# A change to a kernel

A Trainium2 kernel in raw Bass. Each change is traced through the code before it is run; then its result is given, and at the end why.

## The inputs

From the reference program:

~~~python
kernel_name = 'mk_decoder_preln_d1_seqx_r4_ac97d9'
~~~

The reference program's inputs, by name, type and shape:

~~~text
x: float32 [4, 512, 256]
ctx_1024: float32 [4, 512, 256]
mask_Bx1xSxS2_if1: int32 [4, 1, 512, 512]
L0_attn_ln_scale: float32 [256]
L0_attn_ln_bias: float32 [256]
L0_attn_w_qkv: float32 [256, 768]
L0_attn_w_proj: float32 [256, 256]
L0_attn_b_proj: float32 [256]
L0_xattn_Wq: float32 [256, 256]
L0_xattn_bq: float32 [256]
L0_xattn_Wk: float32 [256, 256]
L0_xattn_bk: float32 [256]
L0_xattn_Wv: float32 [256, 256]
L0_xattn_bv: float32 [256]
L0_xattn_Wo: float32 [256, 256]
L0_xattn_bo: float32 [256]
L0_ffn_gate_W: float32 [256, 8]
L0_ffn_mlp_W1: float32 [4, 256, 1024]
L0_ffn_mlp_b1: float32 [4, 1024]
L0_ffn_mlp_W2: float32 [4, 1024, 256]
L0_ffn_mlp_b2: float32 [4, 256]
L0_ffn_kan_ln_g0: float32 [4, 256]
L0_ffn_kan_ln_b0: float32 [4, 256]
L0_ffn_kan_sl_W0: float32 [4, 2048, 512]
L0_ffn_kan_sl_b0: float32 [4, 512]
L0_ffn_kan_ln_g1: float32 [4, 512]
L0_ffn_kan_ln_b1: float32 [4, 512]
L0_ffn_kan_sl_W1: float32 [4, 4096, 256]
L0_ffn_kan_sl_b1: float32 [4, 256]
~~~

## The kernel

This version passes the check below. Parts that the changes do not touch are left out, as marked.

~~~python
from contextlib import ExitStack
import numpy as np
import concourse.bass as bass
from concourse import mybir
F32 = mybir.dt.float32
F32R = mybir.dt.float32r
BF16 = mybir.dt.bfloat16
I32 = mybir.dt.int32
U32 = mybir.dt.uint32
ALU = mybir.AluOpType
ACT = mybir.ActivationFunctionType
AX_X = mybir.AxisListType.X
P = 128
B, S, D = 4, 512, 256
TT = S // P
NT = B * TT
KC = D // P
H, HD = 16, 16
HP = H // 2
HG = H // 4
GP = HP // HG
PAD = 32
EPS = 1e-5
MASKED = -2.0 ** 60
SCORE_SCALE = 1.0 / float(np.sqrt(HD))
class Count:
    def __init__(self, eng, sem, base=0):
        self.eng, self.sem, self.base, self.n = eng, sem, base, 0
    def link(self, ins):
        self.n += 1
        ins.then_inc(self.sem, 1)
    def settle(self):
        self.eng.wait_ge(self.sem, self.base + self.n)
    def __call__(self, ins):
        self.link(ins)
        self.settle()
def inverse_deviation(settled, moments, variance, inverse, guess, bits):
    dve = settled.eng
    settled(dve.tensor_scalar(variance, moments, EPS, None, ALU.add))
    settled(dve.tensor_scalar(bits.bitcast(I32), variance.bitcast(I32), 1, None, ALU.logical_shift_right))
    settled(dve.tensor_scalar(inverse.bitcast(I32), bits.bitcast(I32), -1.0, float(0x5F3759DF), ALU.mult, ALU.add))
    for _ in range(3):
        settled(dve.tensor_tensor(guess, inverse, inverse, ALU.mult))
        settled(dve.tensor_tensor(guess, guess, variance, ALU.mult))
        settled(dve.tensor_scalar(guess, guess, -0.5, 1.5, ALU.mult, ALU.add))
        settled(dve.tensor_tensor(inverse, inverse, guess, ALU.mult))
def attention(nc, cross, X, psum, const, dram, load_constants=None, prepare_constants=None, store=None):
    k = "x" if cross else "s"
    SRC = 2 if cross else 1
    UNITS = 8
    SCORES = 4 * TT
    SCORES_IN = (3, 3, 3, 3, 2, 2, 0, 0)
    SPLIT_AT = (1, 2, 3, 7)
    TILES = H * TT
    SPLITS = SRC * KC + 2 * KC
    LN = 1 if cross else 2
    NORM_STEPS = TT * LN - 1
    S_BANK, C_BANK, ITEM_BANK, O_BANK = 0, 2, 5, 7
    def items(g, first=False, last=False):
        units = [([], []) for _ in range(UNITS)]
        def put(u, *item, late=False):
            units[u][late].append(item)
        ahead, group = divmod(g + 2, HG)
        if not (last and ahead):
            for i, (at_k, at_q) in enumerate(((2, 3), (5, 6)) if g == 2 else ((0, 1), (2, 5))):
# ... lines 66 to 72 stand in the diff
            if cross:
                put(2, "MT", 0, TT - 1, late=True)
            put(6, "OUT", -1, 0)
            put(7, "OUT", -1, 1, late=True)
        if g == 1 and not last:
            if cross:
                put(1, "T", 1, 0, late=True)
                put(4, "T", 1, 1, late=True)
            put(5, "T", 1, SRC * KC - 2, late=True)
            put(6, "T", 1, SRC * KC - 1)
        if g == 2 and not last:
            put(0, "K", 1, 0)
            put(1, "Q", 1, 0)
            put(4, "V", 1, 0, late=True)
            put(5, "V", 1, 1, late=True)
        if g == 3 and not last:
            put(6, "K", 1, 1)
            put(7, "Q", 1, 1, late=True)
            if cross:
                for t in range(TT - 1):
                    put(2 * t + 2, "MT", 1, t, late=True)
        return units
    prologue = [("T", 0, i) for i in range(SRC * KC)]
    for c in range(KC):
        prologue += [("K", 0, c), ("Q", 0, c)]
        prologue += [(kind, 0, GP * c + i) for i in range(GP) for kind in ("KD", "QD")]
    SCORES_FROM = prologue.index(("QD", 0, GP - 1)) + 1
    prologue += [("V", 0, i) for i in range(2)]
    if cross:
        prologue += [("MT", 0, t) for t in range(TT)]
    prologue += [("M", 0, 0)]
    count = lambda units: sum(len(early + late) for early, late in units)
    END = [("N", 0, HG - 1), ("OUT", 0, 0), ("OUT", 0, 1)]
    IN_FIRST = len(prologue) + count(items(0, first=True))
    IN_ROUND = sum(count(items(g)) for g in range(HG))
    assert IN_ROUND % 2 == 0
    SPLIT_OF = {("T", i): i for i in range(SRC * KC)}
    SPLIT_OF.update({(kind, c): SRC * KC + 2 * c + i for c in range(KC) for i, kind in enumerate(("K", "Q"))})
    with ExitStack() as ctx:
        def sb(name, shape, dt=F32):
            return ctx.enter_context(nc.sbuf_tensor(f"{k}_{name}", shape, dt))
        def sem(name):
            return ctx.enter_context(nc.semaphore(f"{k}_{name}"))
        wq, wk, wv = ([sb(f"{n}_{part}", [P, KC, D], F32R) for part in "hl"] for n in ("wq", "wk", "wv"))
        wo_h, wo_l = sb("wo_h", [P, HG, D], F32R), sb("wo_l", [P, HG, D], F32R)
        bias_out = sb("bias_out", [P, D])
        stats = const["x_stats"] if cross else sb("stats", [P, NT, 6])
        moments = sb("moments", [P, LN, NT, 2])
        inverse, work = sb("inverse", [P, LN, NT]), sb("work", [P, 3, NT])
        Z = sb("Z", [P, TT, D])
        full = sb("full", [P, 2, S])
        source_h, source_l = sb("source_h", [P, SRC, KC, S], F32R), sb("source_l", [P, SRC, KC, S], F32R)
        base_h, base_l = sb("base_h", [P, KC, 2, S], F32R), sb("base_l", [P, KC, 2, S], F32R)
        KT, V, max_cols = const["KT"], const["V"], const["max_cols"]
        QT = sb("QT", [P, HP, S], F32R)
        V_next = Z
        neg_max = sb("neg_max", [P, 2, TT, 4])
        probsT = sb("probsT", [P, 2, 4, S])
        OT = sb("OT", [P, 2, S])
        inv_rows = sb("inv_rows", [P, S])
        OT_h, OT_l = sb("OT_h", [P, HG, S], F32R), sb("OT_l", [P, HG, S], F32R)
        weights_in, wo_in, small_in = sem("weights_in"), sem("wo_in"), sem("small_in")
        w_high, w_low, const_in = sem("w_high"), sem("w_low"), const["in"]
        if cross:
            bias_scaled = sem("bias_scaled")
        else:
            x_in, x_rest_in, cleared, marked = sem("x_in"), sem("x_rest_in"), sem("cleared"), sem("marked")
        new_stats = sem("new_stats")
        stats_steps = []
        item_ready, item_read = sem("item_ready"), [sem("item_read_0"), sem("item_read_1")]
        stats_step, ln_step, max_step, z_ready = sem("stats_step"), sem("ln_step"), sem("max_step"), sem("z_ready")
        residual_step, low_ready, v_placed = sem("residual_step"), sem("low_ready"), sem("v_placed")
        scores_ready, max_ready, max_split = sem("scores_ready"), sem("max_ready"), sem("max_split")
        scoresT_ready, probs_ready, inverted = sem("scoresT_ready"), sem("probs_ready"), sem("inverted")
        av_ready, o_out, norm_step = sem("av_ready"), sem("o_out"), sem("norm_step")
        if cross:
            CTX = sb("CTX", [P, TT, D])
            mask = sb("mask", [P, TT, S], I32)
            mask_bias, mask_biasT = sb("mask_bias", [P, TT, S], BF16), sb("mask_biasT", [P, TT, S], BF16)
            bias_kq = sb("bias_kq", [P, KC, 2])
# ... lines 153 to 275 left out
        def wait_read(eng, at):
            eng.wait_ge(item_read[at[1] % 2], at[0] * (IN_ROUND // 2) + at[1] // 2 + 1)
        with nc.Block() as block:
# ... lines 279 to 287 left out
                @block.sync
                def _(sp):
                    load(sp)
                    ctx_rows = dram["ctx"].rearrange("(b t p) d -> b p t d", b=B, p=P)
                    mask_rows = dram["mask"].rearrange("b (t p) s -> b p t s", p=P)
                    with sp.Fori(1, B) as b:
                        sp.wait_ge(low_ready, b * SPLITS - SPLITS + KC)
                        sp.dma_start(CTX[:], ctx_rows[bass.ds(b, 1)].rearrange("o p t d -> (o p) t d")
                                     ).then_inc(ctx_in, 16)
                        sp.wait_ge(mask_ready, b * TT)
                        sp.dma_start(mask[:], mask_rows[bass.ds(b, 1)].rearrange("o p t s -> (o p) t s")
                                     ).then_inc(mask_in, 16)
            @block.gpsimd
            def _(pool):
                def add_residual(b):
                    tiles = bias_out[:].unsqueeze(1).to_broadcast([P, TT, D])
                    pool.wait_ge(z_ready, b + 1)
                    pool.sem_inc(const["pool_waited"], 1)
                    Xb = X[:, bass.ds(b * TT, TT), :]
                    if cross:
                        pool.tensor_tensor(Xb, Xb, tiles, ALU.add).then_inc(residual_step, 1)
                    else:
                        pool.tensor_tensor(Xb, Xb, X1[:], ALU.add).then_inc(residual_step, 1)
                        pool.wait_ge(residual_step, b * 2 + 1)
                        pool.sem_inc(const["pool_waited"], 1)
                        pool.tensor_tensor(Xb, Xb, tiles, ALU.add).then_inc(residual_step, 1)
                def low_part(item, b, n):
                    kind, _, i = item
                    s = SPLIT_OF[kind, i]
                    if kind == "T":
                        hi, lo = (x[:, i // KC, i % KC, :] for x in (source_h, source_l))
                    else:
                        hi, lo = (x[:, i, "KQ".index(kind), :] for x in (base_h, base_l))
                    wait_read(pool, n)
                    pool.tensor_tensor(lo, full[:, s % 2, :], hi.bitcast(F32), ALU.subtract).then_inc(low_ready, 1)
                def place_values(b, g):
                    at = V_next[:].rearrange("p t (h d) -> p t h d", h=H)
                    pool.sem_inc(const["pool_waited"], 1)
                    pool.tensor_copy(V[:, :, 4 * g:4 * g + 4, 0:HD], at[:, :, 4 * g:4 * g + 4, :]).then_inc(v_placed, 1)
                def convert_mask(b, t):
                    pool.sem_inc(const["pool_waited"], 1)
                    pool.tensor_scalar(mask_bias[:, t, :], mask[:, t, :], 0.0, MASKED,
                                       ALU.is_equal, ALU.mult).then_inc(mask_ready, 1)
                def split_weighted(b, g, n):
                    at = b * (2 * HG) + 2 * g + 2
                    o = OT[:, g % 2, :]
                    wait_read(pool, n)
                    pool.sem_inc(const["pool_waited"], 1)
                    pool.tensor_scalar(OT_h[:, g, :], o, 1.0, 0.0, ALU.mult, ALU.add).then_inc(norm_step, 1)
                    pool.wait_ge(norm_step, at + 1)
                    pool.tensor_tensor(OT_l[:, g, :], o, OT_h[:, g, :].bitcast(F32), ALU.subtract).then_inc(norm_step, 1)
                def prepare():
                    pool.sem_inc(norm_step, 2)
                    if not cross:
                        clear(pool)
                    low_weights(pool, 0)
                    if not cross:
                        low_weights(pool, 1)
                    for i, item in enumerate(prologue):
                        n = (0, i)
                        if item[0] in ("T", "K", "Q"):
                            low_part(item, 0, n)
                        if cross and item == ("T", 0, KC - 1):
                            low_weights(pool, 1)
                        if cross and item == ("K", 0, 0):
                            pool.wait_ge(mask_in, 16)
                            convert_mask(0, 0)
                            convert_mask(0, 1)
                        if item == ("Q", 0, 0):
                            if cross:
                                convert_mask(0, 2)
                                convert_mask(0, 3)
                            low_weights(pool, 2)
                        if item == ("Q", 0, 1):
                            low_weights(pool, 3)
                        if item == ("V", 0, 0):
                            pool.wait_ge(small_in, SMALL)
                            add_residual(0)
                        if item == ("V", 0, 1):
                            wait_read(pool, n)
                            for g in range(HG):
                                place_values(0, g)
                def step(b, g, n, first, last):
                    for u, (early, late) in enumerate(items(g, first, last)):
                        if cross and not last and g == 2 and 2 <= u < 2 + TT:
                            if u == 2:
                                pool.wait_ge(mask_in, b * 16 + 32)
                            pool.wait_ge(max_ready, b * (SCORES * HG) + SCORES * HG - SCORES + 4 * (u - 2) + 4)
                            convert_mask(b + 1, u - 2)
                        if u == 6 and g == 2 and not last:
                            add_residual(b + 1)
                        if u == 5 and g == 3 and not last:
                            for v in range(3):
                                pool.wait_ge(av_ready, b * NT + 4 * v + 4)
                                place_values(b + 1, v)
                        if u == 5 and g == 0 and not first:
                            pool.wait_ge(av_ready, b * NT)
                            place_values(b, 3)
                        for item in early + late:
                            if item[0] == "N":
                                split_weighted(b + item[1], item[2], n)
                            elif item[0] in ("T", "K", "Q"):
                                low_part(item, b + 1, n)
                            n = next_item(n)
                        if not cross and u in SPLIT_AT:
                            split.cut(pool, b, len(SPLIT_AT) * g + SPLIT_AT.index(u))
                n = sections(pool, prepare, step)
                split_weighted(B - 1, HG - 1, n)
                pool.wait_ge(norm_step, 2 * HG * B + 2)
            @block.tensor
            def _(pe):
                ident, ident_b, ident_r = const["ident"], const["ident_b"], const["ident_r"]
                def item_products(item, b, n):
                    kind, ahead, i = item
                    b = b + ahead
                    out = bank_of(n)
                    if n[1] >= 2:
                        wait_read(pe, (n[0], n[1] - 2))
                    if kind == "T":
                        if i == 0 and cross:
                            pe.wait_ge(ctx_in, b * 16 + 16)
                        if i == (SRC - 1) * KC:
                            pe.wait_ge(z_ready, b + 1)
                        what, c = (CTX if cross and i < KC else Z), i % KC
                        for t in range(TT):
                            ins = pe.transpose(out[:, t * P:(t + 1) * P], what[:, t, c * P:(c + 1) * P], ident)
                    elif kind in ("K", "Q"):
                        pe.wait_ge(low_ready, b * SPLITS + (KC if kind == "K" else SRC * KC))
                        if isinstance(b, int) and b == 0:
                            pe.wait_ge(w_low, 1 if kind == "K" else 2)
                        (wh, wl), s = (wk, 0) if kind == "K" else (wq, SRC - 1)
                        at = slice(i * P, (i + 1) * P)
                        terms = [(wh[:, c, at], x[:, s, c, :]) for c in range(KC) for x in (source_h, source_l)]
                        terms += [(wl[:, c, at], source_h[:, s, c, :]) for c in range(KC)]
                        for j, (lhsT, rhs) in enumerate(terms):
                            ins = pe.matmul(out, lhsT, rhs, start=(j == 0), stop=(j == len(terms) - 1))
                    elif kind == "V":
                        pe.wait_ge(low_ready, b * SPLITS + KC)
                        if isinstance(b, int) and b == 0:
                            pe.wait_ge(w_low, 3)
                        for t in (2 * i, 2 * i + 1):
                            at = slice(t * P, (t + 1) * P)
                            terms = [(source_h[:, 0, c, at], w[:, c, :]) for c in range(KC) for w in wv]
                            terms += [(source_l[:, 0, c, at], wv[0][:, c, :]) for c in range(KC)]
                            for j, (lhsT, rhs) in enumerate(terms):
                                ins = pe.matmul(out[:, (t % 2) * D:(t % 2 + 1) * D], lhsT, rhs,
                                                start=(j == 0 and t % 2 == 0), stop=(j == len(terms) - 1),
                                                skip_group_check=True)
                    elif kind in ("KD", "QD"):
                        c, which = i // 4, "KQ".index(kind[0])
                        pe.wait_ge(low_ready, b * SPLITS + SPLIT_OF[kind[0], c] + 1)
                        for part, x in enumerate((base_h, base_l)):
                            ins = pe.matmul(out, const["select"][:, i % 4, which, part, :], x[:, c, which, :],
                                            start=(part == 0), stop=(part == 1))
                    elif kind == "MT":
                        pe.wait_ge(mask_ready, b * TT + TT)
                        for t in range(TT):
                            ins = pe.transpose(out[:, 0:S // 2].bitcast(BF16)[:, t * P:(t + 1) * P],
                                               mask_bias[:, t, i * P:(i + 1) * P], ident_b)
                    elif kind == "M":
                        pe.wait_ge(max_split, b * HG + i + 1)
                        for t in range(TT):
                            ins = pe.matmul(out[:, t * P:(t + 1) * P], max_cols[:, t, :], ident_r,
                                            start=True, stop=True)
                    elif kind == "N":
                        pe.wait_ge(o_out, b * HG + i + 1)
                        ins = pe.matmul(out, const["spread"], OT[:, i % 2, :], start=True, stop=True)
                    elif kind == "OUT":
                        pe.wait_ge(norm_step, b * (2 * HG) + 2 * HG + 2)
                        for t in (2 * i, 2 * i + 1):
                            at = slice(t * P, (t + 1) * P)
                            terms = [(OT_h[:, g, at], w[:, g, :]) for g in range(HG) for w in (wo_h, wo_l)]
                            terms += [(OT_l[:, g, at], wo_h[:, g, :]) for g in range(HG)]
                            for j, (lhsT, rhs) in enumerate(terms):
                                ins = pe.matmul(out[:, (t % 2) * D:(t % 2 + 1) * D], lhsT, rhs,
# ... lines 463 to 514 left out
                def step(b, g, n, first, last):
# ... lines 516 to 520 left out
                    for u, (early, late) in enumerate(items(g, first, last)):
# ... lines 522 to 539 left out
                        for item in late:
# ... lines 541 to 548 left out
            def _(act):
# ... lines 550 to 616 left out
                def step(b, g, n, first, last):
                    for u, (early, late) in enumerate(items(g, first, last)):
# ... lines 619 to 624 left out
                        for item in late:
# ... lines 626 to 630 left out
            def _(dve):
                def read_item(item, b, n):
                    kind, ahead, i = item
                    b = b + ahead
                    if kind not in ("V", "MT", "N", "OUT"):
# ... lines 636 to 649 left out
                    elif kind == "N":
# ... lines 651 to 710 left out
                def step(b, g, n, first, last):
# ... lines 712 to 715 left out
                    for u, (early, late) in enumerate(items(g, first, last)):
# ... lines 717 to 723 left out
                        for item in early + late:
# ... lines 725 to 983 left out
        self.past, self.which, self.begin = (
            sb("past", [P, GROUPS + 1, E]), sb("which", [P, GROUPS + 1]), sb("begin", [P, GROUPS + 1]))
# ... lines 986 to 1139 left out
def mlp_experts(nc, X, psum, const, dram, share, hT_h, hT_l, router, dispatch, split, early, first, table, store, summed_in):
# ... lines 1141 to 1146 left out
    with ExitStack() as ctx:
# ... lines 1148 to 1162 left out
        with nc.Block() as block:
            @block.sync
            def _(sp):
# ... lines 1166 to 1179 left out
                with nc.allow_non_contiguous_dma(reason="4096 bias values, once"):
# ... lines 1181 to 1380 left out
class KanParams:
# ... lines 1382 to 1390 left out
    def load(self, sp):
        with self.nc.allow_non_contiguous_dma(reason="6144 values, once"):
# ... lines 1393 to 1730 left out
        for which, parts in enumerate(((0, 1, 0), (0, 0, 1))):
# ... lines 1732 to 1813 left out
~~~

## The check

Each version is built for the chip and then run in the instruction-level simulator with its race detector on. The run must end, and the outputs must be finite and agree with the reference within bounds. A version can fail by a data race, a semaphore race, a deadlock, NaN or inf, wrong values, a read of memory that it has not written, or a refusal by the build. The simulator fills memory that was never written with NaN and refuses most reads of bytes that still belong to an earlier tile.

## Change 1, to the kernel above

~~~diff
--- before.py
+++ after.py
@@ -66,7 +66,7 @@
                 put(at_k, "KD", ahead, GP * group + i)
                 put(at_q, "QD", ahead, GP * group + i, late=(g == 2 and i == 0))
         if not first:
-            put(2, "N", -1 if g == 0 else 0, (g - 1) % HG, late=True)
+            put(2 if g == 0 else 5, "N", -1 if g == 0 else 0, (g - 1) % HG, late=True)
         if not (last and g == HG - 1):
             put(7, "M", *divmod(g + 1, HG))
         if g == 0 and not first:
~~~

### Trace

1. One hunk, in `items`. For g = 0 the "N" item stays late in unit 2. For g = 1, 2, 3 it goes late into unit 5. It touches the item order (hence each item's index n and bank), `OT`, `inv_rows`, `OT_h`/`OT_l`, and the semaphores `o_out`, `item_ready`, `item_read`, `norm_step`. No shape or name changes.

2. Does any count move? Each g still puts exactly one "N" when not first. `count(items(g))` is therefore unchanged, and so are `IN_FIRST`, `IN_ROUND` and its evenness. Every engine walks the same `items`, so PE, Pool and the readers agree on the new n. `wait_read` computes `at[0] * (IN_ROUND // 2) + at[1] // 2 + 1`, which depends only on position.

3. New order for the self block. At g=1, unit 5 late holds N(0), then T(SRC*KC-2) = T(0), because the N put stands above the T put; T(1) follows in unit 6. At g=2, unit 5 has KD early, then N(1) and V(1) late. At g=3, unit 5 has QD early and N(2) late. In the cross block g=3 also has MT late in units 2, 4 and 6, and T(2) follows N at g=1.

4. Can the parity swap cause a semaphore race on `item_read[n % 2]`? Intermediate items such as KD change parity. PE runs `if n[1] >= 2: wait_read(pe, (n[0], n[1] - 2))` before writing item n, so the reader of n can increment only after the reader of n-2 has. Two increments of one semaphore stay ordered whichever engine reads. The bank is also free by the same wait.

5. Does PE meet `pe.wait_ge(o_out, b * HG + i + 1)` later or sooner? Later: at g=1 the threshold is 4b+1, formerly met by unit 2 late. The producer's placement is left out, but it served a wait three units earlier, so a later consumer cannot lack it unless the producer's next trip needs this N.

6. Does it? `OT[:, g % 2]` has two slots. N(0) at step 1 unit 5 reads slot 0; its next owner is group 2, whose O is complete around step 3. Pool's own `av_ready` wait for `b * NT + 12` at step 3, unit 5 agrees with group 2's products finishing by then. Group 1 uses slot 1. Middle trip: N(2) at step 3 unit 5 uses slot 0, and the next batch's group 0 fills it around the following step 1. Wrap: N(3) stays at step 0 unit 2, after N(2), in order. The slot reuse distance is still more than a step.

7. `norm_step` by hand: base 2. Batch 0: N(0) has at=2, waits 3, ends at 4; N(1) ends at 6; N(2) at 8; N(3) at 10. OUT of batch 0 waits 0+8+2 = 10, in units 6 and 7 of the next step 0, after N(3) at unit 2. That relation did not move. The final wait is 2·4·4+2 = 34, matched by 16 groups of two plus 2.

8. `OT_h[:, 0, :]` rewritten while OUT still reads it? Pool's split waits `wait_read(pool, n)` on N(0) at step 1, an item issued by PE after both OUT items; the Trainium skill states MATMULs complete in program order. The gap grew.

9. Pool neighbours in unit 5: at g=3 the `av_ready` waits (4, 8, 12 over b*16) precede the N split. Could PE need N(2)'s split before reaching 12? PE reads no `norm_step` except at OUT; N(2) itself needs all of group 2 in `OT`, so av 12 comes before it. At g=0 `place_values(b, 3)` has no new neighbour.

10. `full[:, s % 2]` and `low_part`: the relative order of T, K and Q is unchanged. At g=1, Pool does the N split, then T(0). The split waits only for N's own read and its own `norm_step`. PE's T needs read n-2 and `z_ready`, neither downstream of that T, so no cycle shows. Two late items in one unit already occur in cross g=0 (N, MT in unit 2).

11. `Z` is also `V_next`: V items at g=2 follow T at g=1, and N touches neither. V(1) now comes directly after N(1); PE waits on `low_ready` for it, which precedes N on Pool.

12. Last round: g=3 with last puts N(2) in unit 5, then `END` begins with N(3); the order holds. The ACT and DVE step bodies, the `OT` writer's `norm_step` threshold and `inv_rows` handling are left out, so those lines remain unchecked.

13. Weighing: counts hold, all engines share the order, and thresholds are monotone. The riskiest access is the delayed read of `OT[:, i % 2, :]` against its refill, held by two-slot spacing and `norm_step`; bank reuse is closed by `wait_read(pe, (n[0], n[1] - 2))`. The forecast is a pass, with residual doubt from the omitted writer.

Verdict before the run: it passes the check (chance of passing: 83 in 100).

### Result

The version failed with a data race.

~~~text
RaceCondition: Single-core race (core 0)
READ(s_Z) without proper synchronization with prior op WRITE(s_Z) which is DVE instruction #235, but this READ is only synchronized with DVE instructions through #234.
Prior Instruction I-3650 : DVE TensorCopy wait:S[s_v_placed]>=R[DVE_tmp_3339] out=[dt.float32@s_Z_set+512:[[1024, 128], [1, 512]]] in=[dt.float32@psum_set+3072:[[4096, 128], [1, 512]]]  update:S[s_item_read_1]++1
Current Instruction I-657 :  PL TensorCopy out=[dt.float32@V_set:[[2048, 128], [512, 4], [32, 4], [1, 16]]] in=[dt.float32@s_Z_set:[[1024, 128], [256, 4], [1, 64]]]  update:S[s_v_placed]++1
~~~

## Trying a fix

DVE's `TensorCopy`, #235, writes floats 512 to 1023 of `s_Z`, the upper half of `V_next`; the size and offset fit item `("V", 1, 1)`. Pool's `place_values` reads them knowing DVE only through #234. In `step`, the call at g == 3, u == 5 waits for `av_ready` alone, which concerns `V`'s old readers. Its order after V(1) used to come from `split_weighted`: N(2) in unit 2 waited for a later item's read. The changed `put` moves N(2) late into unit 5, behind `place_values`; Pool's last read wait is now N(1), directly before V(1). A repair must make Pool wait for V(1)'s own read, as `prepare` does. Pool's item loop holds that index `n`, and one wait covers all four `place_values` calls, in both blocks.

~~~diff
--- before.py
+++ after.py
@@ -389,4 +389,6 @@
                             elif item[0] in ("T", "K", "Q"):
                                 low_part(item, b + 1, n)
+                            elif item == ("V", 1, 1):
+                                wait_read(pool, n)
                             n = next_item(n)
                         if not cross and u in SPLIT_AT:
~~~

Pool now waits for V(1)'s read at step 2, unit 5, before any `place_values` of that batch. V(0) comes earlier, so its copy is covered as well. No increment or item is added, so all thresholds hold. The new risk is a cycle: V(1) needs `low_ready` and earlier placements, which Pool issued before this wait, and Pool already waits for N(1) one item earlier. Left-out lines could still hide another order that the old N place supplied. Chance of passing: 87 in 100.

The patched version passed the check.

The run confirms that one `wait_read(pool, n)` closes the race in this kernel; it was not run on a chip. The patch cures the fault and keeps N's new place. The wait comes in step 2, ahead of the first need in step 3, so Pool's `add_residual(b + 1)` can no longer go ahead of V(1)'s read. That `av_ready` "concerns `V`'s old readers" rests on left-out lines. The sentence "A repair must make Pool wait for V(1)'s own read" is too strict: before the change, the wait for N(2)'s read served.

## Why change 1 failed

With no barrier between, a read on one engine needs a wait that counts the write on the other, or a later compute instruction or drain of that engine, or a chain of waits that leads back to one of these. Before the change, with step 3's first index called n, V(1) was n-3 and N(2) was n+3: one parity, one `item_read`, so N(2)'s wait also counted V(1). The Trainium skill's architecture page calls unsynchronised concurrent access by independent engines a real hazard, so a chip could read stale `Z`; whether its timing would expose this is not run.

The trace in hindsight. Step 11 is where the fault was missed: "`Z` is also `V_next`: V items at g=2 follow T at g=1, and N touches neither". That holds, but it checked which buffers N uses, not which wait moves with it. The same step noticed that V(1) directly follows N(1), but asked only about PE's `low_ready`.

Step 9 saw that the `av_ready` waits precede the N split and tested this for a cycle, not for what orders the read of `Z`. In the failing version, Pool's printed waits from V(1) to `place_values(b + 1, 0)` are on `z_ready`, Pool's own `residual_step` and `av_ready`; none of them names V(1), and the body of `split.cut` is not printed. In `prepare`, the same copies stand behind `wait_read(pool, n)` for V(1), which showed the need.

Step 1's list of what the change touches already lacked `Z`, and step 13 weighed the wrong access: it called the read of `OT[:, i % 2, :]` the riskiest and forecast a pass.

Step 6's refill times for `OT` were estimates, not shown by printed lines. The patched version keeps the moved N and passes. The counts in steps 2 and 7 recount correctly.

To carry over. When an item that carries a wait is moved on one engine's queue, list every access on that engine between its old and new place, and find for each what still orders it after the earlier accesses to the same bytes on other engines, including buffers the item itself never touches.
